# A change to a kernel

A Trainium2 kernel in raw Bass. Each change is traced through the code before it is run; then its result is given, and at the end why.

## The inputs

From the reference program:

~~~python
kernel_name = 'mk_gnn_ffn_d1_gnn_r32_2f77c2'
~~~

The reference program's inputs, by name, type and shape:

~~~text
x: float32 [3125, 256]
src: int32 [53125]
dst: int32 [53125]
edge_weight: float32 [53125]
L0_gnn_weight: float32 [256, 256]
L0_gnn_bias: float32 [256]
L0_ffn_Wg: float32 [256, 8]
L0_ffn_bg: float32 [8]
L0_ffn_W1: float32 [8, 256, 1024]
L0_ffn_b1: float32 [8, 1024]
L0_ffn_W2: float32 [8, 1024, 256]
L0_ffn_b2: float32 [8, 256]
~~~

## The kernel

This version passes the check below. Parts that the changes do not touch are left out, as marked.

~~~python
import concourse.bass as bass
# ... lines 2 to 8 stand in the diff
    def mark(self, ins):
        self.n += 1
        ins.then_inc(self.sem, 1)
        return self.n
    def need(self, n):
        self.eng.wait_ge(self.sem, n)
    def own(self, ins):
        self.need(self.mark(ins))
class EdgeSems:
    def __init__(self, sem, name, ring):
        self.idx = sem(f"s_{name}_idx")
        self.window = sem(f"s_{name}_window")
        self.used = sem(f"s_{name}_used")
# ... lines 22 to 25 left out
        self.index, self.first, self.blocks, self.nodes = index, first_block * rows, blocks, blocks * rows
        self.a, self.z = first_block, first_block + blocks
class NodeSet:
    def __init__(self, index, chunks, nodes_up_to, tile):
        self.index, self.chunks = index, chunks
        self.last = chunks[-1]
        self.room = index + -(-nodes_up_to // tile)
class ChunkSems:
    def __init__(self, sem, chunks):
        self.x = [sem(f"s_chunk_x{c.index}") for c in chunks]
        self.stored = [sem(f"s_stored{c.index}") for c in chunks]
        self.sent = [sem(f"s_sent{c.index}") for c in chunks]
# ... lines 38 to 42 left out
class TileSems:
    def __init__(self, sem, halves):
# ... lines 45 to 48 left out
        self.result, self.biased, self.weighed, self.stored, self.ready = (
            sem(f"s_{n}") for n in ("result", "biased", "weighed", "stored", "ready"))
        self.added = [sem(f"s_added{h}") for h in range(halves)]
def gnn_moe_layer(nc, x, src, dst, edge_w, w_gnn, b_gnn, w_gate, b_gate, w1, b1, w2, b2, out):
    f32, f32r, i32 = mybir.dt.float32, mybir.dt.float32r, mybir.dt.int32
    ACT, ALU, AX = mybir.ActivationFunctionType, mybir.AluOpType, mybir.AxisListType
    N, D = x.shape
    E = src.shape[0]
    X = w_gate.shape[1]
    H = w1.shape[2]
    KD, KH = D // 128, H // 128
    EPS = 1e-5
    NEG = -3.0e38
    P, NB, CB = 125, 25, 5
# ... lines 63 to 65 left out
    T = 256
    TH = T // 128
    NQ = KH // 2
    SC = 1024
    STEPS = KD * H // SC
    assert PAD_ROWS == 2 * T and KD * H == KH * D
    GT, WIN, NR = 4, 48, 8
    GE = GT * 128
    NG = -(-E // GE)
    NP = NG // 2
    RING = NR * GT
    QUADS = NG // NR
    assert NP * 2 == NG and QUADS * NR == NG
    LAST = E - (NG - 1) * GE
# ... lines 80 to 82 left out
    CHUNKS, SETS = [], []
    for blocks in CHUNK_BLOCKS:
        a = len(CHUNKS)
        for n in blocks:
            CHUNKS.append(Chunk(len(CHUNKS), CHUNKS[-1].z if CHUNKS else 0, n, P))
        SETS.append(NodeSet(len(SETS), CHUNKS[a:], CHUNKS[-1].z * P, T))
    L0 = len(CHUNK_BLOCKS[0])
    CM = max(c.blocks for c in CHUNKS)
    STILL = len(SETS) - 1
    NV = STILL * X
    ROOM = SETS[-1].room
    TPE = ROOM - STILL
    MAX_TILES = NV + X + (2 * N - X) // T
    NT = MAX_TILES + 2
    AHEAD = NV - 1
    NTR = NT - AHEAD
    assert CHUNKS[-1].z == NB
    MORE = 369
    COMPLETE = [-(-((c.first + c.nodes) * E // N + MORE) // (2 * GE)) for c in CHUNKS[:-1]] + [NP]
    def pairs_beside(c):
        return c.blocks + 1 if c.index < L0 - 1 else 1
# ... lines 104 to 123 stand in the diff
    for v, e in enumerate(VISITS):
        still = v >= X and v % X < 2
        LOADS.append(LOADS[v - 1 - 2 * (v % X)] if still else max(LOADS, default=-1) + 1)
    WEIGHTS = [VISITS[LOADS.index(n)] for n in range(max(LOADS) + 1)]
    def is_new(v):
        return 2 <= v < len(VISITS) and LOADS[v] not in LOADS[:v]
    SPLIT_AT = {1 + n: (n // (2 * STEPS), 1 + n // STEPS % 2, n % STEPS) for n in range(4 * STEPS)}
    assert max(SPLIT_AT) < COMPLETE[0] and len(SPLIT_AT) == X
    WIDE = D + 3
    xn_d = nc.dram_tensor("xn_d", (N, D), f32, kind="Internal").ap()
    y_d = nc.dram_tensor("y_d", ((X * ROOM + 1) * T, WIDE), f32, kind="Internal").ap()
    r_d = nc.dram_tensor("r_d", ((AHEAD) * T, D), f32, kind="Internal").ap()
# ... lines 136 to 142 left out
    EDGE_ROWS = ((0, 96), (96, NG - 1))
    with ExitStack() as ctx:
        def sb(name, shape, dt=f32, stack=ctx):
            return stack.enter_context(nc.sbuf_tensor(name, shape, dt))
# ... lines 147 to 156 left out
        fill = sb("fill", [128, TH, WIDE])
# ... lines 158 to 160 left out
        slot_ph = sb("slot_ph", [128, TH])
        pad_i = sb("pad_i", [128, TH], i32)
        node_row = sb("node_row", [128, NB])
        chunk_end = sb("chunk_end", [1, len(CHUNKS) - 1])
        bias_bc = sb("bias_bc", [128, D])
        bg_bc = sb("bg_bc", [128, X])
        wg_sb = sb("wg_sb", [128, KD, X])
        wn_sb = sb("wn_sb", [128, KD, D])
        b1_in = sb("b1_in", [X * KH, 128])
        b1_t = sb("b1_t", [128, X * KH])
        b2_bc = sb("b2_bc", [128, X, D])
# ... lines 172 to 180 left out
        idx_ring = sb("idx_ring", [128, RING], i32)
        G = sb("G", [128, RING, D])
        S = sb("S", [128, RING, WIN])
        xr = sb("xr", [P, 2, CM, D])
# ... lines 185 to 203 left out
        trow_i, expert_i = sb("trow_i", [1, NTR], i32), sb("expert_i", [1, NTR], i32)
        first_i, end_i = sb("first_i", [1, X], i32), sb("end_i", [1, X], i32)
        slot_tab = sb("slot_tab", [128, NT, TH])
        add_i = sb("add_i", [128, TH], i32)
        def weight_parts(k):
            with ExitStack() as under:
                raw = [sb(f"w1_raw_{k}", [128, KD, H], f32, under), sb(f"w2_raw_{k}", [128, KH, D], f32, under)]
            w1_lo, w2_lo = sb(f"w1_lo_{k}", [128, KD, H], f32r), sb(f"w2_lo_{k}", [128, KH, D], f32r)
            w1_hi, w2_hi = sb(f"w1_hi_{k}", [128, KD, H], f32r), sb(f"w2_hi_{k}", [128, KH, D], f32r)
# ... lines 213 to 216 left out
        with ExitStack() as early:
            x_sb = sb("x_sb", [P, NB, D], f32, early)
            xn_sb = sb("xn_sb", [P, NB, D], f32, early)
            e_int, xe_int = (sb(n, [NG, GE], i32, early) for n in ("e_int", "xe_int"))
            e_f, xe_f, we_f, rel_f = (sb(n, [NG, GE], f32, early) for n in ("e_f", "xe_f", "we_f", "rel_f"))
            base_f = sb("base_f", [NG, 4], f32, early)
        parts.append(weight_parts(1))
        hf = sb("hf", [128, 2, 2, T])
        h_hi = sb("h_hi", [128, KH, T], f32r)
        h_lo = sb("h_lo", [128, KH, T], f32r)
# ... lines 227 to 233 stand in the diff
        ps_h = pb("ps_h", [128, 2, 512])
        ps_o = pb("ps_o", [128, 512])
        ps_g = pb("ps_g", [128, 512])
        ps_y = pb("ps_y", [128, 512])
        ps_m = pb("ps_m", [128, 512])
        ps_agg = pb("ps_agg", [128, 2, 512])
        ps_b1 = ps_m[:, 256:256 + X * KH]
        places = (ps_m[:, 0:256], ps_m[:, 256:512], ps_y[:, 0:256], ps_y[:, 256:512])
        assert D == 256 and CM <= len(places)
# ... lines 243 to 247 left out
        s_fill = [sem(f"s_fill{s.index}") for s in SETS]
        s_old, s_old_i = [sem(f"s_old{n}") for n in range(len(OLD))], [sem(f"s_old_i{n}") for n in range(len(OLD))]
        s_old_added, s_pads = sem("s_old_added"), sem("s_pads")
# ... lines 251 to 257 left out
        pre, main = EdgeSems(sem, "pre", NR), EdgeSems(sem, "main", NR)
        ch = ChunkSems(sem, CHUNKS)
        q = TileSems(sem, TH)
# ... lines 261 to 275 left out
        def fill_rows(eng, s, e):
            a = SETS[s.index - 1].room if s.index else 0
            tiles = s.room - a + (s is SETS[-1] and e == X - 1)
            row = (e * ROOM + a) * T
            rows = y_d[row:row + tiles * T, :].rearrange("(a h p) d -> h p a d", p=128, h=TH)
            for h in range(TH):
                eng.dma_start(rows[h, :, :, :], fill[:, h, :].unsqueeze(1).to_broadcast(
                    [128, tiles, WIDE])).then_inc(s_fill[s.index], 16)
        def bounds(eng, e):
            first = eng.value_load(first_i[0:1, e:e + 1], min_val=1, max_val=MAX_TILES - 1 - AHEAD)
            end = eng.value_load(end_i[0:1, e:e + 1], min_val=2, max_val=MAX_TILES - AHEAD)
# ... lines 287 to 301 left out
        def _(sp):
# ... lines 303 to 322 left out
            def store_x1(c):
                sp.wait_ge(ch.y, c.z)
                for a, z in SPANS:
                    sp.dma_start(of_chunk(out, c)[a:z, :, :],
                                 xr[a:z, c.index % 2, 0:c.blocks, :]).then_inc(ch.stored[c.index], 16)
            load_x(CHUNKS[0])
            load_x(CHUNKS[1])
            sp.wait_ge(s_const, 1)
            sp.dma_start(out[N + T:N + 2 * T, :].rearrange("(h p) d -> p h d", p=128), fill[:, :, 0:D]).then_inc(s_pads, 16)
# ... lines 332 to 335 left out
            sp.dma_start(b2_bc[:, :, :], b2.partition_broadcast(128)).then_inc(s_b2, 16)
            def fill_paced(s, e):
                sp.wait_ge(main.used, RING + 2 * FILL_AT[s.index][e] * GT)
                fill_rows(sp, s, e)
            for e in range(X):
                fill_paced(SETS[0], e)
            for c in SETS[0].chunks:
                if c.index:
                    sp.wait_ge(ch.stored[c.index - 1], 32)
                    load_x(CHUNKS[c.index + 1])
                store_x1(c)
                if c.index < L0 - 1:
                    for e in range(4 * c.index, 4 * c.index + 4):
                        fill_paced(SETS[1], e)
            sp.wait_ge(ch.stored[L0 - 1], 32)
            load_x(CHUNKS[L0 + 1])
            def load_tile(row):
                sp.dma_start(yg[:, :, :], y_d[row, :].rearrange("(h p) d -> p h d", p=128)).then_inc(q.tile_in, 16)
            def tile_row(r):
                return sp.value_load(trow_i[0:1, bass.ds(r, 1)], min_val=0, max_val=X * ROOM) * T
            def rows_sent(s):
                for c in s.chunks:
                    sp.wait_ge(ch.sent[c.index], 32 * c.blocks)
            def first_rows(v):
                row = (VISITS[v] * ROOM + v // X) * T
                return slice(row, row + T)
            def place_free(n):
                sp.wait_ge(q.tile_t, n + 1)
                sp.wait_ge(q.meta, n * 4 + 3)
# ... lines 365 to 371 stand in the diff
                                 r_d[v * T:(v + 1) * T, :].rearrange("(h p) d -> p h d", p=128)).then_inc(s_old[n], 16)
            rows_sent(SETS[0])
            load_tile(first_rows(0))
            place_free(0)
            load_tile(first_rows(1))
            for v in range(NV):
                if v in RANK_AT:
                    store_x1(RANK_AT[v])
                if v - 1 in RANK_AT and RANK_AT[v - 1].index + 2 < len(CHUNKS):
                    sp.wait_ge(ch.stored[RANK_AT[v - 1].index], 32)
                    load_x(CHUNKS[RANK_AT[v - 1].index + 2])
                if v < X:
                    fill_rows(sp, SETS[2], v)
                new_sweep = (v + 2) % X == 0
# ... lines 386 to 397 stand in the diff
                    load_tile(first_rows(v + 2))
            sp.wait_ge(q.route, 1)
            row = tile_row(2)
            place_free(NV)
            load_tile(bass.ds(row, T))
            sp.wait_ge(q.stored, NV * 16)
            load_old(1)
            for e in SWEEP[STILL]:
                first, end = bounds(sp, e)
                with sp.Fori(first, end) as r:
                    row = tile_row(r + 2)
                    place_free(r + AHEAD + 1)
                    load_tile(bass.ds(row, T))
            sp.wait_ge(q.tile_in, (end + AHEAD + 2) * 16)
            sp.sem_inc(s_over, 1)
            for done in ch.stored:
                sp.wait_ge(done, 32)
        @block.gpsimd
        def _(pool):
            own = Order(pool, s_pool).own
            def ramp(to, pattern, base=0, step=0):
                own(pool.iota(to, pattern, base=base, channel_multiplier=step, allow_small_or_imprecise_dtypes=True))
            pool.memset(we_f[:, :], 0.0).then_inc(s_edge_zero, 1)
            own(pool.memset(ident[:, :], 0.0))
            own(pool.affine_select(out=ident[:, :], in_=ident[:, :], compare_op=ALU.not_equal, fill=1.0,
                                   base=0, pattern=[[-1, 128]], channel_multiplier=1))
            pool.sem_inc(s_ident, 1)
            own(pool.memset(ones[:, :], 1.0))
            own(pool.affine_select(out=tri[:, :], in_=ones[:, :], compare_op=ALU.is_gt, fill=0.0,
# ... lines 427 to 432 left out
            ramp(slot_ph[:, :], [[128, TH]], step=1)
            ramp(pad_i[:, :], [[128, TH]], base=N, step=1)
            ramp(room_row[:, :], [[ROOM * T, X]])
            ramp(run[:, :], [[ROOM * T, X]])
            ramp(room_tile[:, :], [[ROOM, X]], base=STILL)
            for k in range(STILL):
                a = SWEEP[k]
                ramp(slot_tab[:, k * X:(k + 1) * X, :], [[(a[1] - a[0]) * ROOM * T, X], [128, TH]],
                     base=(a[0] * ROOM + k) * T, step=1)
            for c in CHUNKS:
                ramp(node_row[:, c.a:c.z], [[1, c.blocks]], base=c.first, step=c.blocks)
# ... lines 444 to 454 left out
            pool.sem_inc(s_const, 1)
            pool.wait_ge(s_tables, 1)
            n_pre = pool.value_load(before_i[0:1, 0:1], min_val=0, max_val=NWIN)
            pool.wait_ge(s_xn_rows, 32 * NC)
            with pool.If(n_pre):
                with pool.Fori(0, n_pre) as ps:
                    with pool.Fori(0, QUADS) as i:
                        for h in range(RING // 2):
                            pool.wait_ge(pre.idx, (ps * QUADS + i) * (RING // 2) + h + 1)
                            pool.sem_inc(s_go, 1)
                            for k in (2 * h, 2 * h + 1):
                                pool.indirect_dma_start(G[:, k, :], None, xn_d,
                                                        bass.IndirectOffsetOnAxis(idx_ring[:, k:k + 1], 0)).then_inc(pre.gathered[k // GT], 16)
                pool.wait_ge(pre.acc, n_pre * NG + 2)
            pool.sem_inc(s_go, 1)
            def gather_pairs(a, z):
                for n in range(2 * a, 2 * z):
                    for c in range(GT):
                        k = n % NR * GT + c
                        if n >= NR:
                            pool.wait_ge(main.used, n * GT + c + 1)
                        pool.indirect_dma_start(G[:, k, :], None, xn_d,
                                                bass.IndirectOffsetOnAxis(src_t[:, n, c:c + 1], 0)).then_inc(main.gathered[n % NR], 16)
            def send(c):
                s = next(s for s in SETS if c in s.chunks)
                pool.wait_ge(ch.pos, c.index + 1)
                if c is s.chunks[0]:
                    pool.wait_ge(s_fill[s.index], 16 * X * TH)
                pool.sem_inc(s_go, 1)
                for b in range(c.blocks):
                    for j in range(2):
                        pool.indirect_dma_start(y_d, bass.IndirectOffsetOnAxis(pos_i[:, j, c.a + b:c.a + b + 1], 0),
                                                yr[:, c.index % 2, b, :], None).then_inc(ch.sent[c.index], 16)
            def add_old(n, tiles):
                pool.wait_ge(s_old[n], 16 * len([v for tiles in OLD[n] for v in tiles]))
                pool.wait_ge(s_old_i[n], 1)
                pool.wait_ge(s_old_added, 16 * TH * sum(map(len, olds)))
                for v in tiles:
                    for h in range(TH):
                        pool.indirect_dma_start(out, bass.IndirectOffsetOnAxis(old_i[:, v, h:h + 1], 0),
                                                G[:, v * TH + h, :], None, compute_op=ALU.add).then_inc(s_old_added, 16)
                olds.append(tiles)
            olds = []
            def add_tile(r):
                pool.wait_ge(q.ready, (r + 1) * (TH + 1))
# ... lines 500 to 519 stand in the diff
            pool.wait_ge(q.route, 1)
            for i, e in enumerate(SWEEP[STILL]):
                first, end = bounds(pool, e)
                for h in range(TH):
                    pool.wait_ge(q.added[h], first * 16)
                pool.sem_inc(s_go, 1)
                if i in OLD_AT:
                    add_old(1, OLD_AT[i])
                pool.wait_ge(s_old_added, 16 * TH * sum(map(len, olds)))
                with pool.Fori(first, end) as r:
                    add_tile(r - 1)
            add_tile(end - 1)
            for h in range(TH):
                pool.wait_ge(q.added[h], (end + 1) * 16)
        @block.scalar
        def _(act):
            full = (NG - 1) * GE
            def edge_rows(to, a, done, fill_up):
                rows = a[0:full].rearrange("(g j) -> g j", j=GE)
                for first, last in EDGE_ROWS:
                    act.dma_start(to[first:last, :], rows[first:last, :]).then_inc(done, 16)
                act.dma_start(to[NG - 1:NG, 0:LAST], a[full:E].rearrange("(g j) -> g j", g=1)).then_inc(done, 16)
                if fill_up:
                    act.dma_start(to[NG - 1:NG, LAST:GE],
# ... lines 544 to 569 left out
            with act.If(n_pre):
                with act.Fori(0, n_pre) as ps:
                    with act.Fori(0, QUADS) as i:
                        for h in range(RING // 2):
                            act.wait_ge(pre.used, (ps * QUADS + i) * RING + 2 * h + 2)
                            nc.scalar.activation(idx_ring[:, 2 * h:2 * h + 2],
                                                 src_v[:, bass.ds(i * RING + 2 * h, 2)], ACT.Copy).then_inc(pre.idx, 1)
                act.wait_ge(pre.acc, n_pre * NG + 2)
                act.sem_inc(s_over, 1)
# ... lines 579 to 584 left out
            def normalise(c):
                act.wait_ge(ch.scale, c.index + 1)
                if c.index >= 2:
                    act.wait_ge(ch.sent[c.index - 2], 32 * CHUNKS[c.index - 2].blocks)
# ... lines 589 to 603 left out
            for u in sorted(SPLIT_AT):
                act.wait_ge(main.used, RING + 2 * u * GT)
# ... lines 606 to 611 left out
            def hidden(e, g):
                for j in range(NQ):
                    act.wait_ge(q.hidden, g * NQ + j + 1)
                    act.wait_ge(q.h_split, g * NQ + j + 1)
# ... lines 616 to 619 left out
                    act.wait_ge(q.gelu, (g * NQ + j) * 2 + 6)
# ... lines 621 to 631 left out
            for v in range(NV):
# ... lines 633 to 645 left out
                if is_new(v + 2):
                    act.wait_ge(q.hidden, (v + 1) * NQ)
                    load_raw(act, LOADS[v + 2], 1)
                    act.wait_ge(q.result, v + 1)
                    load_raw(act, LOADS[v + 2], 2)
            act.wait_ge(q.route, 1)
            for i, e in enumerate(SWEEP[STILL]):
                v = NV + i
                first, end = bounds(act, e)
# ... lines 655 to 657 left out
                if is_new(v + 2):
                    act.wait_ge(q.hidden, (end + AHEAD) * NQ)
# ... lines 660 to 662 left out
                if is_new(v + 2):
                    act.wait_ge(q.result, end + AHEAD)
                    load_raw(act, LOADS[v + 2], 2)
        @block.tensor
        def _(pe):
            pe.wait_ge(s_ident, 1)
            banks = (ps_h[:, 0, :], ps_h[:, 1, :], ps_y[:, :])
            for k, rows in enumerate((xe_f, we_f, rel_f)):
# ... lines 671 to 676 left out
                for c in range(GT):
                    last = nc.tensor.transpose(banks[k][:, c * NG:(c + 1) * NG], rows[:, c * 128:(c + 1) * 128],
                                               ident[0:NG, 0:NG])
                last.then_inc(s_cols, 1)
            pe.wait_ge(s_low, 2)
            for k in range(2):
                last = nc.tensor.transpose(ps_m[0:1, k * 128:k * 128 + NG], base_f[:, 2 * k:2 * k + 1], ident[0:NG, 0:NG])
            last.then_inc(s_cols, 1)
# ... lines 685 to 690 left out
            pe.sem_inc(pre.used, RING)
            pe.sem_inc(main.used, RING)
            with pe.If(n_pre):
                with pe.Fori(0, n_pre) as ps:
                    with pe.Fori(0, QUADS) as i:
                        for k in range(RING):
                            if k % GT == 0:
                                pe.wait_ge(pre.acc, (ps * QUADS + i) * NR + k // GT + 1)
                            pe.wait_ge(pre.window, (ps * QUADS + i) * RING + k + 1)
                            pe.wait_ge(pre.gathered[k // GT], (ps * QUADS + i + 1) * 16 * GT)
                            for m in range(KD):
                                last = sum_chunk(pre, k, m, k % GT == 0 and m == 0, k % GT == GT - 1 and m == KD - 1)
                            last.then_inc(pre.used, 1)
                pe.wait_ge(pre.acc, n_pre * NG + 2)
            pe.wait_ge(s_b1, 16)
            nc.tensor.transpose(ps_b1, b1_in[:, :], ident[0:X * KH, 0:X * KH]).then_inc(s_turned, 1)
            def group(u, j):
                n = 2 * u + j
                pe.wait_ge(main.acc, n + 1)
                pe.wait_ge(main.window, n + 1)
                pe.wait_ge(main.gathered[n % NR], (n // NR + 1) * 16 * GT)
                for c in range(GT):
                    k = n % NR * GT + c
                    for m in range(KD):
                        last = sum_chunk(main, k, m, c == 0 and m == 0, c == GT - 1 and m == KD - 1)
                    last.then_inc(main.used, 1)
# ... lines 717 to 728 left out
            def linear(c, b):
                if b == c.a:
                    pe.wait_ge(main.acc, COMPLETE[c.index] * 2 + 2)
                v = acc[:, :, c.first:c.first + c.nodes].rearrange("q k (p b) -> q k b p", b=c.blocks)
                place = take_place(c, b, ch.sum)
                for m in range(KD):
                    last = nc.tensor.matmul(place[0:P, 0:D], v[:, m, b - c.a, :], wn_sb[:, m, :],
                                            start=(m == 0), stop=(m == KD - 1))
                last.then_inc(ch.lin, 1)
            def gate(c, b):
# ... lines 739 to 741 left out
                for m in range(KD):
                    last = nc.tensor.matmul(ps_gate[:, (b - c.a) * X:(b - c.a + 1) * X], yt_sb[:, b % 2, m, :],
                                            wg_sb[:, m, :], start=(m == 0), stop=(m == KD - 1))
                last.then_inc(ch.gate, 1)
            def turn(c, b):
                pe.wait_ge(ch.y, b + 1)
                place = take_place(c, b, ch.yt_sb)
                for m in range(KD):
                    last = nc.tensor.transpose(place[:, m * 128:m * 128 + P],
                                               yr[:, c.index % 2, b - c.a, m * 128:(m + 1) * 128], ident[0:P, 0:P])
                last.then_inc(ch.yt, 1)
# ... lines 753 to 758 left out
            for c in SETS[0].chunks:
# ... lines 760 to 781 left out
                done = u + pairs_beside(c)
            def transpose_tile(n):
                pe.wait_ge(q.tile_in, n * 16 + 16)
                for h in range(TH):
                    for m in range(KD):
                        last = nc.tensor.transpose(ps_y[:, m * T + h * 128:m * T + (h + 1) * 128],
                                                   yg[:, h, m * 128:(m + 1) * 128], ident[:, :])
                last.then_inc(q.tile_t, 1)
            def tile(load, g, beside=lambda step: None, summed=None):
                w1_hi, w1_lo, w2_hi, w2_lo = parts_of(load)
                pe.wait_ge(q.y_split, g + 1)
                for j in range(NQ):
                    pe.wait_ge(q.gelu, (g * NQ + j) * 2 + 2)
                    for m2_ in range(2):
# ... lines 796 to 798 left out
                        for n, (m, a, b) in enumerate(terms):
                            last = nc.tensor.matmul(ps_h[:, j % 2, m2_ * T:(m2_ + 1) * T],
                                                    a[:, m, c * 128:(c + 1) * 128], b[:, m, :],
                                                    start=(n == 0), stop=(n == len(terms) - 1))
                    last.then_inc(q.hidden, 1)
# ... lines 804 to 809 left out
                for j in range(NQ):
                    pe.wait_ge(q.h_split, g * NQ + j + 3)
                    for c in (2 * j, 2 * j + 1):
                        for n, (a, b) in enumerate(((h_hi, w2_hi), (h_hi, w2_lo), (h_lo, w2_hi))):
                            for h in range(TH):
                                last = nc.tensor.matmul(ps_o[:, h * D:(h + 1) * D], a[:, c, h * 128:(h + 1) * 128],
                                                        b[:, c, :], start=(c == 0 and n == 0 and h == 0),
                                                        stop=(c == KH - 1 and n == 2 and h == TH - 1))
                    if j == NQ - 1:
                        last.then_inc(q.result, 1)
                    beside(NQ + j)
            transpose_tile(0)
            pe.sem_inc(q.biased, 1)
            pe.sem_inc(q.stored, 16)
            pe.sem_inc(q.gelu, 4)
            pe.sem_inc(q.h_split, 2)
            for v in range(NV):
                sums = groups_of(v, group)
                def beside(step):
                    sums()
                    if v in LINEAR_AT:
                        c = LINEAR_AT[v]
                        halves = ([b for b in range(c.a, c.z) if b < c.a + 2], [b for b in range(c.a, c.z) if b >= c.a + 2])
                        if step == 0:
# ... lines 834 to 853 stand in the diff
            pe.wait_ge(q.route, 1)
            for i, e in enumerate(SWEEP[STILL]):
                load = LOADS[NV + i]
                first, end = bounds(pe, e)
                pe.wait_ge(s_split1, STEPS * (load + 1))
                with pe.Fori(first, end) as r:
                    tile(load, r + AHEAD)
        @block.vector
        def _(dve):
# ... lines 863 to 865 left out
            def aggregate(a, z, seen):
                for b in range(a, z):
                    need(seen[b - a])
                    last = mark(V.bn_aggr(mv[:, b, :], bn[:, b, :]))
                need(last)
            def scales(a, z):
                own(V.reciprocal(nwt[:, a:z], sq[:, a:z]))
                own(V.tensor_tensor(nwt[:, a:z], nwt[:, a:z], ve[:, a:z], ALU.mult))
                own(V.tensor_tensor(nwt[:, a:z], nwt[:, a:z], sq[:, a:z], ALU.add))
# ... lines 875 to 877 left out
            def chunk_scales(c):
                a, z = c.a, c.z
                v, r, t, i = ve[:, a:z], nwt[:, a:z], sq[:, a:z], guess[:, a:z]
                own(V.tensor_scalar(v, mv[:, a:z, 1], EPS, None, ALU.add))
                own(V.tensor_scalar(i, v.bitcast(i32), 1, None, ALU.arith_shift_right))
                own(V.tensor_scalar(r.bitcast(i32), i, -1, 0x5f3759df, ALU.mult, ALU.add))
                for n in range(3):
                    own(V.tensor_tensor(t, r, r, ALU.mult))
                    own(V.scalar_tensor_tensor(out=t, in0=t, scalar=0.25 ** n, in1=v, op0=ALU.mult, op1=ALU.mult))
                    own(V.scalar_tensor_tensor(out=r, in0=t, scalar=-3.0, in1=r, op0=ALU.add, op1=ALU.mult))
# ... lines 888 to 890 left out
            def lowest():
# ... lines 892 to 894 left out
                dve.sem_inc(s_low, 1)
                own(V.tensor_reduce(base_f[:, 1:2], e_f[:, :], AX.X, ALU.max))
                own(V.tensor_tensor(base_f[:, 2:3], base_f[:, 1:2], base_f[:, 0:1], ALU.subtract))
                dve.sem_inc(s_low, 1)
# ... lines 899 to 903 left out
            for c in range(NC + 1):
                if c < NC:
# ... lines 906 to 908 left out
                    V.tensor_scalar(ve[:, a:z], mv[:, a:z, 1], EPS, 0.25, ALU.add, ALU.mult).then_inc(s_var, 1)
# ... lines 910 to 932 left out
            dve.sem_inc(s_tables, 1)
# ... lines 934 to 937 left out
            def add(q, base, j):
                to = acc[:, :, bass.ds(base, WIN)]
                V.tensor_tensor(to, to, ps_agg[:, j, 0:KD * WIN].rearrange("q (k w) -> q k w", k=KD),
                                ALU.add).then_inc(q.acc, 1)
            def base_of(n):
                return dve.value_load(base_i[0:1, n], min_val=0, max_val=N)
            dve.sem_inc(pre.acc, 2)
            dve.sem_inc(main.acc, 2)
            n_pre = dve.value_load(before_i[0:1, 0:1], min_val=0, max_val=NWIN)
            with dve.If(n_pre):
                with dve.Fori(0, n_pre) as ps:
                    with dve.Fori(0, QUADS) as i:
                        for k in range(RING):
                            dve.wait_ge(pre.used, (ps * QUADS + i) * RING + k + 1)
                            window(pre, k, bass.ds(i * RING + k, 1))
                        for j in range(NR):
                            base = base_of(bass.ds(i * NR + j, 1))
                            dve.wait_ge(pre.used, (ps * QUADS + i + 1) * RING + (j + 1) * GT)
                            dve.wait_ge(pre.acc, (ps * QUADS + i) * NR + j + 2)
                            add(pre, base, j % 2)
                    V.tensor_scalar(rel_v, rel_v, float(-WIN), None, ALU.add).then_inc(s_next, 1)
                    V.tensor_scalar(base_r[:, :], base_r[:, :], float(WIN), float(N), ALU.add, ALU.min).then_inc(s_next, 1)
# ... lines 960 to 962 left out
                dve.wait_ge(pre.acc, n_pre * NG + 2)
                V.memset(ew_v, 0.0).then_inc(s_next, 1)
                dve.wait_ge(s_next, n_pre * 3 + 1)
                dve.sem_inc(s_over, 1)
# ... lines 967 to 971 left out
            def weigh(n, marked):
                need(marked)
                place = S[:, n % NR * GT:(n % NR + 1) * GT, :]
                V.tensor_tensor(place, place, ew_t[:, n, :].unsqueeze(2).to_broadcast(shape),
                                ALU.mult).then_inc(main.window, 1)
            dve.wait_ge(main.used, RING)
# ... lines 978 to 982 left out
            def group(u, j):
                n = 2 * u + j
                base = base_of(slice(n, n + 1))
                dve.wait_ge(main.used, RING + (n + 1) * GT)
                dve.wait_ge(main.acc, n + 2)
# ... lines 988 to 1007 left out
            def residual_block(c, b):
                dve.wait_ge(ch.lin, both(c, b))
                place = xr[:, c.index % 2, b - c.a, :]
                V.tensor_tensor(place, places[b - c.a][0:P, :], place, ALU.add).then_inc(ch.sum, 1)
# ... lines 1012 to 1019 left out
            def logits(c):
                B = c.blocks
                dve.wait_ge(ch.gate, c.z)
                V.tensor_tensor(lg[:, 0:B, :], ps_gate[:, 0:B * X].rearrange("p (b e) -> p b e", e=X),
                                bg_bc[0:P, :].unsqueeze(1).to_broadcast([P, B, X]), ALU.add).then_inc(ch.logits, 1)
            def choose(c):
# ... lines 1026 to 1044 left out
                V.tensor_tensor(cut(mask), oh[:, 0, 0:B, :], oh[:, 1, 0:B, :], ALU.add).then_inc(ch.mask, 1)
                V.tensor_tensor(cut(dl), cut(m2), cut(m1), ALU.subtract).then_inc(ch.delta, 1)
            def place_rows(c):
                B = c.blocks
                rows = yr[:, c.index % 2, 0:B, :]
                dve.wait_ge(ch.turned, c.index + 1)
                mark(V.tensor_copy(rows[:, :, D], node_row[0:P, c.a:c.z]))
                mark(V.tensor_scalar(rows[:, :, D + 2], th[:, 0:B], -0.5, -0.5, ALU.mult, ALU.add))
                dve.wait_ge(ch.rank, c.index + 1)
                tot = ps_tot[:, 0:B * X].rearrange("p (b e) -> p b e", e=X)
                own(V.tensor_copy(cum[:, 0, :], run[:, :]))
                for b in range(1, B):
                    own(V.tensor_tensor(cum[:, b, :], cum[:, b - 1, :], tot[:, b - 1, :], ALU.add))
                own(V.tensor_tensor(run[:, :], cum[:, B - 1, :], tot[:, B - 1, :], ALU.add))
                own(V.tensor_tensor(slotpos[:, 0:B, :], cum[0:P, 0:B, :],
                                    ps_rank[:, 0:B * X].rearrange("p (b e) -> p b e", e=X), ALU.add))
                own(V.tensor_tensor(prod[:, :, 0:B, :], oh[:, :, 0:B, :],
                                    slotpos[:, 0:B, :].unsqueeze(1).to_broadcast([P, 2, B, X]), ALU.mult))
                own(V.tensor_reduce(pos[:, :, 0:B], prod[:, :, 0:B, :], AX.X, ALU.add))
                own(V.tensor_copy(rows[:, :, D + 1], pos[:, 0, 0:B]))
                own(V.tensor_copy(pos_i[:, :, c.a:c.z], pos[:, :, 0:B]))
                dve.sem_inc(ch.pos, 1)
                for s in SETS[:STILL]:
                    if c is s.last:
                        own(V.scalar_tensor_tensor(out=run[:, :], in0=room_row[:, :], scalar=float((s.index + 1) * T),
                                                   in1=run[:, :], op0=ALU.add, op1=ALU.max))
            def sweep_tables():
                own(V.scalar_tensor_tensor(out=cnt[:, :], in0=room_row[:, :], scalar=-1.0, in1=run[:, :],
                                           op0=ALU.mult, op1=ALU.add))
                own(V.tensor_scalar(cnt[:, :], cnt[:, :], float(-STILL * T), None, ALU.add))
                own(V.tensor_tensor(cmp[:, :, :], thr[:, :, :], cnt[:, :].unsqueeze(2).to_broadcast([128, X, TPE]), ALU.is_lt))
                own(V.tensor_reduce(tl[:, :], cmp[:, :, :], AX.X, ALU.add))
                own(V.tensor_scalar(tl[:, :], tl[:, :], 1.0, None, ALU.max))
                own(V.tensor_copy(scx[0][:, SHX:SHX + X], tl[:, :]))
                cx, step = 0, 1
                while step < X:
                    a, b = scx[cx], scx[1 - cx]
                    own(V.tensor_tensor(b[:, SHX:SHX + X], a[:, SHX:SHX + X], a[:, SHX - step:SHX + X - step], ALU.add))
                    cx, step = 1 - cx, step * 2
                own(V.tensor_scalar(end_f[:, :], scx[cx][:, SHX:SHX + X], 1.0, None, ALU.add))
                own(V.tensor_tensor(first_f[:, :], end_f[:, :], tl[:, :], ALU.subtract))
                own(V.tensor_copy(first_i[:, :], first_f[0:1, :]))
                own(V.tensor_copy(end_i[:, :], end_f[0:1, :]))
                own(V.tensor_tensor(shift[:, :], room_tile[:, :], first_f[:, :], ALU.subtract))
                shape = [128, X, NTR]
                tiles = iota_w[:, 0:NTR].unsqueeze(1).to_broadcast(shape)
                own(V.tensor_tensor(ge1[:, :, :], tiles, first_f[:, :].unsqueeze(2).to_broadcast(shape), ALU.is_ge))
                own(V.tensor_reduce(past[:, :], ge1[:, :, :].rearrange("p e g -> p g e"), AX.X, ALU.add))
                own(V.tensor_scalar(past[:, :], past[:, :], -1.0, 0.0, ALU.add, ALU.max))
                own(V.tensor_copy(expert_i[:, :], past[0:1, :]))
                own(V.tensor_tensor(ge2[:, :, :], tiles, end_f[:, :].unsqueeze(2).to_broadcast(shape), ALU.is_ge))
                own(V.tensor_tensor(ge1[:, :, :], ge1[:, :, :], ge2[:, :, :], ALU.subtract))
                own(V.tensor_tensor(ge1[:, :, :], ge1[:, :, :], shift[:, :].unsqueeze(2).to_broadcast(shape), ALU.mult))
                own(V.tensor_reduce(trow[:, :], ge1[:, :, :].rearrange("p e g -> p g e"), AX.X, ALU.add))
                own(V.tensor_tensor(trow[:, :], trow[:, :], iota_w[:, 0:NTR], ALU.add))
                own(V.tensor_scalar(past[:, :], iota_w[:, 0:NTR], end_f[:, X - 1:X], float(X * ROOM), ALU.is_ge, ALU.mult))
                own(V.tensor_tensor(trow[:, :], trow[:, :], past[:, :], ALU.max))
                own(V.tensor_copy(trow_i[:, :], trow[0:1, :]))
                shape = [128, NT - NV, TH]
                own(V.scalar_tensor_tensor(out=slot_tab[:, NV:NT, :], in0=trow[:, 1:NTR].unsqueeze(2).to_broadcast(shape),
                                           scalar=float(T), in1=slot_ph[:, :].unsqueeze(1).to_broadcast(shape),
                                           op0=ALU.mult, op1=ALU.add))
                dve.sem_inc(q.route, 1)
            done = 0
            for c in SETS[0].chunks:
# ... lines 1110 to 1115 left out
                if c.index < L0 - 1:
# ... lines 1117 to 1125 left out
                    place_rows(c)
                    beside()
                    bias(CHUNKS[c.index + 1])
                else:
# ... lines 1130 to 1136 left out
                    place_rows(c)
                done = u + pairs_beside(c)
            dve.wait_ge(s_b2, 16)
            def tile_marks(n):
                at = bass.ds(n, 1)
                V.tensor_copy(node_tab[:, at, :], yg[:, :, D].unsqueeze(1)).then_inc(q.meta, 1)
                V.tensor_tensor(eq_t[:, at, :], yg[:, :, D + 1].unsqueeze(1), slot_tab[:, at, :],
                                ALU.is_equal).then_inc(q.meta, 1)
                dve.wait_ge(q.meta, n * 4 + 2)
                V.tensor_tensor(s_t[:, at, :], eq_t[:, at, :], yg[:, :, D + 2].unsqueeze(1), ALU.add).then_inc(q.meta, 1)
                dve.wait_ge(q.meta, n * 4 + 3)
                V.scalar_tensor_tensor(out=w_tab[:, at, :], in0=s_t[:, at, :], scalar=-1.0, in1=s_t[:, at, :],
                                       op0=ALU.mult, op1=ALU.max).then_inc(q.meta, 1)
            def tile_low(n):
                dve.wait_ge(q.tile_t, n + 1)
                tile_marks(n)
                dve.wait_ge(q.y_hi, n + 1)
                V.tensor_tensor(flat(y_lo[:, :, :]), ps_y[:, :], flat(y_hi[:, :, :]).bitcast(f32),
                                ALU.subtract).then_inc(q.y_split, 1)
            def hidden_low(g, j):
                js = slice(2 * j, 2 * j + 2)
# ... lines 1158 to 1182 stand in the diff
                own(V.tensor_scalar(s_t[:, b:y, :], node_tab[:, b:y, :], float(N), float(T), ALU.is_ge, ALU.mult))
                own(V.tensor_tensor(old_i[:, b:y, :], s_t[:, b:y, :], node_tab[:, b:y, :], ALU.add))
                dve.sem_inc(s_old_i[n], 1)
            tile_low(0)
            for v in range(NV):
                low = iter([(LOADS[v + 1], which, n) for which in (1, 2) for n in range(STEPS)] if is_new(v + 1) else [])
                def low_step():
                    step = next(low, None)
                    if step is not None:
                        split_low(*step)
                beside = groups_of(v, group)
                seen = []
                for j in range(NQ):
                    hidden_low(v, j)
                    if j == 0 and v in RANK_AT:
                        logits(RANK_AT[v])
                        choose(RANK_AT[v])
                    beside()
                    if v in LINEAR_AT:
                        c = LINEAR_AT[v]
# ... lines 1203 to 1216 stand in the diff
                    beside()
                    low_step()
                if v < AHEAD:
# ... lines 1220 to 1227 stand in the diff
            old_nodes(1)
            dve.wait_ge(q.stored, NV * 16)
            for i, e in enumerate(SWEEP[STILL]):
                v = NV + i
                first, end = bounds(dve, e)
# ... lines 1233 to 1246 stand in the diff
def kernel(**inputs):
    import numpy as np
    import concourse.bacc as bacc
    from concourse.bass_utils import run_bass_kernel_spmd
    nc = bacc.Bacc("TRN2", target_bir_lowering=False, num_devices=1)
    arrays, args = {}, []
    for name in _INS:
        a = np.ascontiguousarray(inputs[name])
# ... lines 1255 to 1257 left out
    args.append(nc.dram_tensor("result", (nodes + PAD_ROWS, features), mybir.dt.float32, kind="ExternalOutput").ap())
    gnn_moe_layer(nc, *args)
    run = run_bass_kernel_spmd(nc, [arrays], core_ids=[0])
    return run.results[0]["result"][:nodes]
~~~

## The check

Each version is built for the chip and then run in the instruction-level simulator with its race detector on. The run must end, and the outputs must be finite and agree with the reference within bounds. A version can fail by a data race, a semaphore race, a deadlock, NaN or inf, wrong values, a read of memory that it has not written, or a refusal by the build. The simulator fills memory that was never written with NaN and refuses most reads of bytes that still belong to an earlier tile. The race detector takes semaphore waits and drains, with what follows from them, as order. Queue order serves between TensorE's matmuls and transposes, except in the row-tile case below; on another engine it does not order a compute instruction's write after an earlier compute instruction's read, whatever the distance. It also counts as data races, when nothing orders them, two engines on one PSUM bank and 32-partition quadrant, reads included; two matmuls from different row tiles of one tiling mode into one bank and quadrant; and two Pool instructions in which different Q7 cores both read or both write the same 16 partitions, the cores being counted from each operand's start partition. A wait on an engine's compute instruction covers its earlier compute instructions. Most reads of SBUF or PSUM bytes last written under another tensor's name are refused, padding included.

## Change 1, to the kernel above

~~~diff
--- before.py
+++ after.py
@@ -2,7 +2,7 @@
 from concourse import mybir
 from contextlib import ExitStack
 PAD_ROWS = 512
-CHUNK_BLOCKS = ((4, 3, 2), (4, 4), (4, 2, 2))
+CHUNK_BLOCKS = ((4, 4, 2), (4, 3), (4, 2, 2))
 class Order:
     def __init__(self, eng, sem):
         self.eng, self.sem, self.n = eng, sem, 0
@@ -104,20 +104,20 @@
     U0 = COMPLETE[L0 - 1] + pairs_beside(CHUNKS[L0 - 1])
     for c, d in zip(SETS[0].chunks, SETS[0].chunks[1:]):
         assert COMPLETE[c.index] + pairs_beside(c) <= COMPLETE[d.index]
-    PAIRS_AT = (3, 3, 3, 3, 3, 2, 2, 2, 2, 3, 2, 2, 1, 0, 0, 0)
+    PAIRS_AT = (3, 3, 4, 3, 2, 2, 2, 2, 2, 2, 1, 2, 1, 0, 0, 0)
     HEAD_U = [U0 + sum(PAIRS_AT[:v]) for v in range(NV + 1)]
     assert HEAD_U[NV] == NP
-    LINEAR_AT = {v: CHUNKS[L0 + n] for n, v in enumerate((3, 5, 9, 11, 13))}
+    LINEAR_AT = {v: CHUNKS[L0 + n] for n, v in enumerate((3, 4, 8, 11, 13))}
     RANK_AT = {v + 1: c for v, c in LINEAR_AT.items()}
     for v, c in LINEAR_AT.items():
         assert HEAD_U[v] >= COMPLETE[c.index]
-    SEND_AT = [COMPLETE[c.index] + pairs_beside(c) + 1 for c in CHUNKS[:L0 - 1]] + [U0]
-    SEND_AT += [min(HEAD_U[v] + 2 + PAIRS_AT[v] // 2, NP) for v in RANK_AT]
+    SEND_AT = [COMPLETE[0] + pairs_beside(CHUNKS[0]) + 2] + [U0 - 1] * (L0 - 2) + [U0 + 1]
+    SEND_AT += [min(HEAD_U[v] + PAIRS_AT[v] // 2 + (3 if c in [s.last for s in SETS] else 4), NP) for v, c in RANK_AT.items()]
     assert sorted(SEND_AT) == SEND_AT and SEND_AT[-1] == NP
     FILL_AT = ([2 + e for e in range(X)], [11 + e for e in range(X)])
-    OLD = ([(7, 8), (6, 9), (5, 10)], [(0,), (1, 14), (2, 13), (3, 12), (4, 11)])
+    OLD = ([(7, 8), (6, 9), (5, 10), (4, 11)], [(0,), (1, 14), (2, 13), (3, 12)])
     OLD_AT = {1 + n: tiles for n, tiles in enumerate(OLD[1])}
-    OLD_SPANS = [[(5, 8), (8, 11)], [(0, 5), (11, AHEAD)]]
+    OLD_SPANS = [[(4, 8), (8, 12)], [(0, 4), (12, AHEAD)]]
     SWEEP = [range(X) if k % 2 == 0 else range(X - 1, -1, -1) for k in range(len(SETS))]
     VISITS = [e for sweep in SWEEP for e in sweep]
     LOADS = []
@@ -227,7 +227,7 @@
         yg = sb("yg", [128, TH, WIDE])
         y_hi = sb("y_hi", [128, KD, T], f32r)
         y_lo = sb("y_lo", [128, KD, T], f32r)
-        ost = sb("ost", [128, TH, D])
+        ost, osw = sb("ost", [128, TH, D]), sb("osw", [128, TH, D])
         ge1, ge2 = (sb(n, [128, X, NTR]) for n in ("ge1", "ge2"))
         eq_t, s_t, w_tab, node_tab = (sb(n, [128, NT, TH]) for n in ("eq_t", "s_t", "w_tab", "node_tab"))
         old_i = sb("old_i", [128, AHEAD, TH], i32)
@@ -365,7 +365,7 @@
             def store_result(v):
                 sp.wait_ge(q.weighed, (v + 1) * TH)
                 sp.dma_start(r_d[v * T:(v + 1) * T, :].rearrange("(h p) d -> p h d", p=128),
-                             ost[:, :, :]).then_inc(q.stored, 16)
+                             osw[:, :, :]).then_inc(q.stored, 16)
             def load_old(n):
                 for v in sorted(v for tiles in OLD[n] for v in tiles):
                     sp.dma_start(G[:, v * TH:(v + 1) * TH, :],
@@ -386,12 +386,12 @@
                 if not new_sweep and v < AHEAD:
                     place_free(v + 1)
                     load_tile(first_rows(v + 2))
+                if HEAD_U[v] == NP and HEAD_U[v - 1] < NP:
+                    sp.wait_ge(main.used, RING + NG * GT)
+                    sp.wait_ge(q.stored, v * 16)
+                    load_old(0)
                 if v < AHEAD:
                     store_result(v)
-                if HEAD_U[v] == NP and HEAD_U[v - 1] < NP:
-                    sp.wait_ge(main.used, RING + NG * GT)
-                    sp.wait_ge(q.stored, (v + 1) * 16)
-                    load_old(0)
                 if new_sweep:
                     rows_sent(SETS[(v + 2) // X])
                     place_free(v + 1)
@@ -500,20 +500,23 @@
                 pool.sem_inc(s_go, 1)
                 for h in range(TH):
                     pool.indirect_dma_start(out, bass.IndirectOffsetOnAxis(add_i[:, h:h + 1], 0),
-                                            ost[:, h, :], None, compute_op=ALU.add).then_inc(q.added[h], 16)
+                                            osw[:, h, :], None, compute_op=ALU.add).then_inc(q.added[h], 16)
             for c, a, z in zip(CHUNKS, [0] + SEND_AT, SEND_AT):
                 gather_pairs(a, z)
+                if c is CHUNKS[-1]:
+                    for h in range(TH):
+                        pool.indirect_dma_start(out, bass.IndirectOffsetOnAxis(pad_i[:, h:h + 1], 0),
+                                                fill[:, h, 0:D], None).then_inc(q.added[h], 16)
+                    pool.wait_ge(s_pads, 16)
+                    for s in SETS[:STILL]:
+                        for d in s.chunks:
+                            pool.wait_ge(ch.stored[d.index], 32)
+                    for h in range(TH):
+                        pool.wait_ge(q.added[h], 16)
+                    for tiles in OLD[0][:2]:
+                        add_old(0, tiles)
                 send(c)
-            for h in range(TH):
-                pool.indirect_dma_start(out, bass.IndirectOffsetOnAxis(pad_i[:, h:h + 1], 0),
-                                        fill[:, h, 0:D], None).then_inc(q.added[h], 16)
-            pool.wait_ge(s_pads, 16)
-            for s in SETS[:STILL]:
-                for c in s.chunks:
-                    pool.wait_ge(ch.stored[c.index], 32)
-            for h in range(TH):
-                pool.wait_ge(q.added[h], 16)
-            for tiles in OLD[0]:
+            for tiles in OLD[0][2:]:
                 add_old(0, tiles)
             for c in SETS[STILL].chunks:
                 pool.wait_ge(ch.stored[c.index], 32)
@@ -834,20 +837,21 @@
                             pe.wait_ge(main.acc, HEAD_U[v] * 2 + 2)
                             for b in range(c.a, c.z):
                                 linear(c, b)
-                        if step == NQ + 1:
+                        late = NQ + 1 if halves[1] else NQ + 2
+                        if step == late:
                             for b in halves[0]:
                                 turn(c, b)
-                        if step == NQ + 2:
+                        if step == late + 1:
                             if halves[1]:
                                 pe.wait_ge(q.y_split, v + 2)
                             for b in halves[1]:
                                 turn(c, b)
                             for b in halves[0]:
                                 gate(c, b)
-                        if step == NQ + 3:
+                        if step == late + 2:
                             for b in halves[1]:
                                 gate(c, b)
-                    if v in RANK_AT and step == 2:
+                    if v in RANK_AT and step == 1:
                         rank(RANK_AT[v])
                 pe.wait_ge(s_split1, STEPS * (LOADS[v] + 1))
                 tile(LOADS[v], v, beside, LINEAR_AT.get(v))
@@ -1158,25 +1162,28 @@
                 dve.wait_ge(q.h_hi, g * NQ + j + 1)
                 V.tensor_tensor(h_lo[:, js, :], hf[:, j % 2, :, :], h_hi[:, js, :].bitcast(f32),
                                 ALU.subtract).then_inc(q.h_split, 1)
-            def bias_and_weigh(g, b2_row, weighed):
+            def with_bias(b2_row):
                 V.tensor_tensor(ost[:, :, :], ps_o[:, :].rearrange("p (h d) -> p h d", h=TH), b2_row.to_broadcast([128, TH, D]), ALU.add).then_inc(q.biased, 1)
+            def weigh_tile(g, weighed):
                 dve.wait_ge(q.meta, g * 4 + 4)
                 dve.wait_ge(q.biased, g + 2)
                 for h in range(TH):
-                    V.tensor_scalar(ost[:, h, :], ost[:, h, :], w_tab[:, bass.ds(g, 1), h], None,
+                    V.tensor_scalar(osw[:, h, :], ost[:, h, :], w_tab[:, bass.ds(g, 1), h], None,
                                     ALU.mult).then_inc(weighed, 1)
             def results_to_store(v):
                 dve.wait_ge(q.result, v + 1)
+                with_bias(b2_bc[:, VISITS[v]:VISITS[v] + 1, :])
                 dve.wait_ge(q.stored, (v + 1) * 16)
-                bias_and_weigh(v, b2_bc[:, VISITS[v]:VISITS[v] + 1, :], q.weighed)
+                weigh_tile(v, q.weighed)
+            def results_in(r):
+                e = dve.value_load(expert_i[0:1, bass.ds(r, 1)], min_val=0, max_val=X - 1)
+                dve.wait_ge(q.result, r + NV)
+                with_bias(b2_bc[:, bass.ds(e, 1), :])
             def results_to_add(r):
-                g = r + AHEAD
-                e = dve.value_load(expert_i[0:1, bass.ds(r, 1)], min_val=0, max_val=X - 1)
-                dve.wait_ge(q.result, g + 1)
                 for h in range(TH):
                     dve.wait_ge(q.added[h], (r + 1) * 16)
-                V.tensor_copy(add_i[:, :], node_tab[:, bass.ds(g, 1), :].rearrange("p a h -> p (a h)")).then_inc(q.ready, 1)
-                bias_and_weigh(g, b2_bc[:, bass.ds(e, 1), :], q.ready)
+                V.tensor_copy(add_i[:, :], node_tab[:, bass.ds(r + AHEAD, 1), :].rearrange("p a h -> p (a h)")).then_inc(q.ready, 1)
+                weigh_tile(r + AHEAD, q.ready)
             def old_nodes(n):
                 (a, z), (b, y) = OLD_SPANS[n]
                 mark(V.tensor_copy(old_i[:, a:z, :], node_tab[:, a:z, :]))
@@ -1203,14 +1210,16 @@
                         for b in range(c.a, c.z):
                             if min(b - c.a, 2) == j:
                                 seen.append(residual_block(c, b))
+                if v in RANK_AT:
+                    place_rows(RANK_AT[v])
                 tile_low(v + 1)
+                if v == NV - 1:
+                    sweep_tables()
                 if v == OLD_SPANS[0][1][1]:
                     old_nodes(0)
                 if v in LINEAR_AT:
                     aggregate(LINEAR_AT[v].a, LINEAR_AT[v].z, seen)
                     chunk_scales(LINEAR_AT[v])
-                if v in RANK_AT:
-                    place_rows(RANK_AT[v])
                 beside()
                 low_step()
                 for j in range(NQ - 2):
@@ -1220,8 +1229,6 @@
                     results_to_store(v)
                 beside()
                 low_step()
-                if v in RANK_AT and RANK_AT[v] is CHUNKS[-1]:
-                    sweep_tables()
                 if v + 1 in LINEAR_AT:
                     bias(LINEAR_AT[v + 1])
             dve.wait_ge(q.meta, NV * 4)
@@ -1233,14 +1240,16 @@
                 with dve.Fori(first, end) as r:
                     g = r + AHEAD
                     hidden_low(g, 0)
-                    results_to_add(r - 1)
+                    results_in(r - 1)
                     for j in range(1, NQ):
                         hidden_low(g, j)
                     tile_low(g + 1)
+                    results_to_add(r - 1)
                 if is_new(v + 1):
                     for which in (1, 2):
                         for n in range(STEPS):
                             split_low(LOADS[v + 1], which, n)
+            results_in(end - 1)
             results_to_add(end - 1)
 _INS = ["x", "src", "dst", "edge_weight", "L0_gnn_weight", "L0_gnn_bias", "L0_ffn_Wg", "L0_ffn_bg",
         "L0_ffn_W1", "L0_ffn_b1", "L0_ffn_W2", "L0_ffn_b2"]
~~~

### Trace

1. The diff, hunk by hunk.
 - `CHUNK_BLOCKS`: chunks are now 4,4,2 | 4,3 | 4,2,2.
 - Schedule tables: `PAIRS_AT`, `LINEAR_AT`, `SEND_AT`, `OLD`, `OLD_SPANS`.
 - New SBUF tile `osw`, of `ost`'s shape (2 KiB per partition).
 - SP: `store_result` reads `osw`; `load_old(0)` moves before `store_result(v)` and waits `v * 16`.
 - Pool: `add_tile` reads `osw`; pad writes and the first two `add_old(0, ...)` move before `send` of the last chunk.
 - PE: `turn`/`gate` steps move by `late`; `rank` moves to step 1.
 - DVE: `bias_and_weigh` is split into `with_bias` (writes `ost`) and `weigh_tile` (`ost` to `osw`).
 - DVE: `place_rows` moves before `tile_low(v + 1)`; `sweep_tables` moves to visit `NV - 1`, after `tile_low`.
 - DVE, last sweep: `results_in` and `results_to_add` are separate calls.

2. Sizes. `PAIRS_AT` has 16 entries and `OLD` names tiles 0 to 14, so NV = 16, AHEAD = 15, X = 8, STILL = 2, STEPS = 2, NQ = 4. NB * P gives N = 3125. With NG a multiple of 8 above 96 and the old sum 31, E = 53125 fits (NG = 104, NP = 52): the old COMPLETE[2] = 20, and 21 + 31 = 52. The new COMPLETE is 9, 17, 22, 30, 36, 44, 49, 52. U0 = 23, and 23 + 29 = 52 closes `HEAD_U[NV] == NP`. The first-set asserts read 9+5 ≤ 17 and 17+5 ≤ 22.

3. HEAD_U is 23, 26, 29, 33, 36, 38, 40, 42, 44, 46, 48, 49, 51, 52, and then 52. LINEAR_AT visits 3, 4, 8, 11, 13 need 30, 36, 44, 49, 52 and have 33, 36, 44, 49, 52. SEND_AT is 16, 22, 24, 41, 42, 51, 52, 52, sorted and ending at NP. All the asserts hold.

4. Can Pool starve PE while it sits in `send`? For c3, 41 pairs are gathered; `ch.pos` comes in visit 4, which needs pairs 36 and 37. Gathering pair 40 needs only pair 36 used. For c4, 42 pairs are gathered; visit 5 needs pairs 38 and 39. For c5, 51 pairs are gathered; visit 9 needs 46 and 47. Pair 51 is gathered before `send(c6)`. The first set's 16, 22 and 24 are no smaller than the pairs its chunks consume before `ch.pos` (14, 22, 23). No cycle appears.

5. Visit 4 now carries both rank of c3 and linear of c4. `xr` and `yr` use halves 1 and 0. SP loaded c3 and c4 up front, and c5 follows `ch.stored[3]` at v = 5. `gate(c4)` overwrites `ps_gate` after `turn(c4)`, which needs `ch.y`. That follows `normalise`, hence `chunk_scales(c4)`, which DVE issues after `logits(c3)`. The PSUM place of `ps_rank` and `take_place` are left out, so no finding rests on them.

6. `load_old(0)` runs at v = 13 and waits q.stored ≥ 208 = 16 + 12*16, so stores 0 to 11 have landed. It reads tiles 4 to 11. One semaphore is shared, and the Trainium skill's DMA page warns about overlapping DMAs on one. Here `weigh_tile(v)` waits `(v + 1) * 16` before `store_result(v)` can issue, so only one store is in flight. G is free by `sp.wait_ge(main.used, RING + NG * GT)`.

7. Pool before `send(c7)`: `add_old` needs `s_old[0]` (SP at v = 13) and `s_old_i[0]` (DVE at v = 12). SP blocks on `rows_sent(SETS[2])` only at v = 14, after that load. Pads are awaited through `s_pads` and `q.added`, and c0 to c4 through `ch.stored`. Each OLD pair (7,8), (6,9), (5,10), (4,11) has one tile per sweep, so the second span's T offset separates the pads. This closes.

8. `osw` in the visits: `weigh_tile(v)` writes it after q.stored ≥ (v+1)*16, and SP reads it after `q.weighed`. `ost` is read after q.biased ≥ g+2 (initial 1 plus g+1 biases). Can `with_bias(v)` overwrite `ost` before `weigh_tile(v - 1)` has read it? `tile_low(v + 1)` sits between them, and its `dve.wait_ge(q.meta, n * 4 + 2)` waits on a later DVE instruction, so the earlier reads are covered.

9. The same question in the last sweep. An iteration ends with `tile_low(g + 1)` and then `results_to_add(r - 1)`, whose `weigh_tile` reads `ost`. The next trip runs `hidden_low(g, 0)`, which waits only `q.h_hi`, then `results_in`, which waits only `q.result` and writes `ost`.
 `q.h_hi` and `q.result` come from tiles gated by `q.y_split`, `q.h_split` and `q.biased`, all set by DVE work before that weigh. The weigh increments `q.ready`, waited on by Pool; DVE meets `q.added` only in the later `results_to_add`. DVE queue order does not order a write after an earlier read. No printed wait orders this pair, so it is a race, in the last sweep.

10. `sweep_tables` at v = 15. It writes `slot_tab[:, NV:NT, :]`, columns 16 onward. Who reads column 16 first? The DVE order at v = 15 is `tile_low(v + 1)`, then `if v == NV - 1: sweep_tables()`. So `tile_low(16)` calls `tile_marks(16)`, whose second instruction takes `slot_tab[:, at, :]` with at = 16.

11. Is column 16 written elsewhere? The Pool ramps run `for k in range(STILL)` over `slot_tab[:, k * X:(k + 1) * X, :]`: k = 0 gives 0..7 and k = 1 gives 8..15. The other printed writer is `sweep_tables`. Before the change it ran at v = 14, the rank visit of the last chunk, ahead of `tile_low(16)`. Pool lines 444 to 454 are left out, but an extra ramp of column 16 would have had no use then, as `sweep_tables` writes it with `trow[:, 1:NTR]`.
 So the comparison at visit 15 reads two [128, 1] columns that nothing has written. If the fill merely flows on, `is_equal` against NaN may give 0 and put the second-choice weight on tile 16's rows.

12. Does anything stop the run from reaching that read? Tile 16 is loaded at v = 14 after `rows_sent(SETS[2])` and transposed by PE; `tile_low(16)` needs no `q.route`. `old_nodes(0)` at v = 12 follows `tile_low(13)`, whose meta wait covers tiles up to 11. The `late` steps peak at NQ + 4 = 8; for two-block chunks that step has an empty half, so nothing is lost. The SBUF total cannot be formed from the printed parts; growth is 2 KiB.

13. Weighing. The read of `slot_tab` column 16 in visit 15 is fixed by DVE program order on every schedule and precedes the `ost` race of the last sweep. The forecast is a read of never-written memory, with the data race second, and NaN or wrong values as other faces of the first fault.

Verdict before the run: it reads memory that it has not written, or goes out of bounds (chance of passing: 4 in 100).

### Result

The version read memory that it had not written, or went out of bounds.

~~~text
RuntimeError: Attempt to read data for sbuf tensor slot_tab (id: 82) accessed memory that's uninitialized
~~~

## Trying a fix

Steps 10 and 11 found it: the uninitialized bytes of slot_tab (id 82) are column 16, read by `tile_low(16)` at visit 15. A repair must put `sweep_tables()` ahead of that call. The `ost` overwrite of step 9 is mended too, by a wait on `q.ready`.

~~~diff
--- before.py
+++ after.py
@@ -1179,4 +1179,5 @@
                 e = dve.value_load(expert_i[0:1, bass.ds(r, 1)], min_val=0, max_val=X - 1)
                 dve.wait_ge(q.result, r + NV)
+                dve.wait_ge(q.ready, r * (TH + 1))
                 with_bias(b2_bc[:, bass.ds(e, 1), :])
             def results_to_add(r):
@@ -1213,7 +1214,7 @@
                 if v in RANK_AT:
                     place_rows(RANK_AT[v])
-                tile_low(v + 1)
                 if v == NV - 1:
                     sweep_tables()
+                tile_low(v + 1)
                 if v == OLD_SPANS[0][1][1]:
                     old_nodes(0)
~~~

`run` is final after `place_rows` at visit 14, and `sweep_tables` waits only on its own work, so column 16 is written before visit 15 compares it. Before `results_in(r)`, the r earlier tiles have raised `q.ready` by `TH + 1` each; the new wait therefore covers their reads of `ost` and cannot block. The left-out PSUM lines and the space total remain the risk, with a hidden second fault possible but less likely than a pass. Chance of passing: 74 in 100.

The patched version ran through, but was refused by a rule of the check.

~~~text
negative_wait: it waits on a semaphore against a negative constant, or a register that may be negative, for which a chip waits for ever: leave such a wait out: ['DVE_tmp_14270', 'DVE_tmp_14403', 'DVE_tmp_14544', 'DVE_tmp_14685', 'DVE_tmp_14826', 'DVE_tmp_14967', 'DVE_tmp_15108', 'DVE_tmp_15249', 'DVE_tmp_15353']
~~~

### A second try, on top of the first

The run shows that the uninitialized read is gone; the first try's second edit fell short. The form of its wait is refused, not the order it supplies. The call `results_in(r - 1)` turns `r * (TH + 1)` into three times the loop register, less three. The message names nine DVE temporaries, as many as the eight sweep loops and the closing `results_in(end - 1)`. The smallest count is zero, since `first` is at least 1, but the subtraction likely leaves a register that may be negative. A repair needs the same order without that subtraction. Right after the weigh, the wait can ask for `(r + 1) * (TH + 1)`, where the added one cancels the caller's subtraction, as in the accepted `q.added` wait. The first call needs none: `tile_low(16)` already covers the earlier reads of `ost`.

~~~diff
--- before.py
+++ after.py
@@ -1179,5 +1179,4 @@
                 e = dve.value_load(expert_i[0:1, bass.ds(r, 1)], min_val=0, max_val=X - 1)
                 dve.wait_ge(q.result, r + NV)
-                dve.wait_ge(q.ready, r * (TH + 1))
                 with_bias(b2_bc[:, bass.ds(e, 1), :])
             def results_to_add(r):
@@ -1186,4 +1185,5 @@
                 V.tensor_copy(add_i[:, :], node_tab[:, bass.ds(r + AHEAD, 1), :].rearrange("p a h -> p (a h)")).then_inc(q.ready, 1)
                 weigh_tile(r + AHEAD, q.ready)
+                dve.wait_ge(q.ready, (r + 1) * (TH + 1))
             def old_nodes(n):
                 (a, z), (b, y) = OLD_SPANS[n]
~~~

After tile r is weighed, DVE has raised `q.ready` exactly `(r + 1) * (TH + 1)` times, so the wait is met by DVE alone and covers both reads of `ost` before the next `with_bias`. The count is the loop register or `end` times three, the form that Pool's `add_tile` uses. The previous version ran through, so a second hidden fault is unlikely; the remaining risk is how the build folds the expression. Chance of passing: 92 in 100.

The patched version passed the check.

The run confirms that the patched version passes; it was not run on a chip. The patch cures the read. No run showed the `ost` race, as neither completed run lacked an `ost` wait, so that hunk is not proven alone; it rests on the code. The new wait also holds any following `hidden_low` or `split_low` until the weighing just issued is done. The first try said that a repair must put `sweep_tables()` ahead of the call; any ordered write of the right slot numbers to column 16 before `tile_low(16)` would serve.

## Why change 1 failed

The rule, no read of unwritten memory, comes from the check; the order comes from the code. Originally the tables were built in visit 14, ahead of `tile_low(16)` in visit 15, which protected column 16.

A chip can be harmed too: where the leftover bytes do not equal the slot numbers, tile 16's first-choice rows get the other weight.

For `ost`, the check's rule is that DVE queue order alone does not order a write after an earlier read.

The trace in hindsight. Steps 10 and 11 decided it, and they hold. The first message confirms an unwritten part, which settles the doubt in step 11 about the left-out Pool lines. Step 5 left PSUM places open because their lines are not printed. Step 6 places the wait on `q.stored` in `weigh_tile`; it stands in `results_to_store`, just ahead of that call, and the conclusion is unchanged. The `ost` race of step 9 was reported by no run; from the printed waits it stands, and the patched version orders it.

To carry over. When a change moves the code that builds a table, list which columns are initialised elsewhere and find the first reader of the remaining ones; the read one tile ahead, `tile_low(v + 1)`, needs the table a visit earlier than its own tile.
